# A change to a kernel

A Trainium2 kernel in raw Bass. Each change is traced through the code before it is run; then its result is given, and at the end why.

## The inputs

From the reference program:

~~~python
kernel_name = 'mk_xattn_ffn_d1_seqx_r4_418a57'
~~~

The reference program's inputs, by name, type and shape:

~~~text
x: float32 [16, 256, 512]
ctx_2048: float32 [16, 256, 512]
L0_ffn_w_gate: float32 [2048, 512]
L0_ffn_w_up: float32 [2048, 512]
L0_ffn_w_down: float32 [512, 2048]
~~~

## The kernel

This version passes the check below. Parts that the changes do not touch are left out, as marked.

~~~python
from collections import namedtuple
from contextlib import ExitStack
import concourse.bass as bass
from concourse import mybir
F32 = mybir.dt.float32
F32R = mybir.dt.float32r
BF16 = mybir.dt.bfloat16
F16 = mybir.dt.float16
ALU = mybir.AluOpType
ACT = mybir.ActivationFunctionType
AX = mybir.AxisListType
P = 128
HEADS, HD = 16, 32
EPS = 1e-5
SCALE = HD ** -0.5
NEG = -3.0e38
P_SCALE = 2.0 ** 15
VP = HD + 1
T_PAIR = 4
H_PAIR = 2 * HEADS
FILLS = H_PAIR // 4
LAG_T, LAG_V = 1, 3
PT = 3
TICKS = H_PAIR + 6
MM_TICK = {4: 15, 2: 13}
STACK_INC = 16 * 3
USES = FILLS + T_PAIR
Step = namedtuple("Step", "heads batches y_tiles fed")
FIRST = Step(range(HEADS, H_PAIR), 2, (2, 3), ())
SECOND = Step(range(H_PAIR), 2, (0, 1, 2, 3), (2, 3))
MIDDLE = Step(range(H_PAIR), 2, (0, 1, 2, 3), (0, 1, 2, 3))
LAST_HEADS = Step(range(HEADS), 0, (0, 1), (0, 1, 2, 3))
LAST = Step(range(0), -1, (), (0, 1))
INPUT_STATS = {(9, 2): (1, 0), (10, 1): (1, 1), (25, 2): (2, 0), (26, 1): (2, 1)}
INPUT_MOMENTS = {(10, 2): 1, (26, 2): 2}
INPUT_RSTD = INPUT_MOMENTS
INPUT_NORM = {(11, 1): 1, (27, 1): 2}
VALUES_1 = {(2, 1): (0, 1), (12, 1): (1, 0), (18, 1): (1, 1), (28, 1): (2, 0)}
VALUES_2 = {(t + 1, 2): which for (t, _), which in VALUES_1.items()}
VALUES_3 = {(t + 2, 0): which for (t, _), which in VALUES_1.items()}
Y_STATS = {(18, 2): 0, (19, 2): 1, (34, 1): 2, (34, 2): 3}
Y_MOMENTS = {(20, 0): 0, (34, 2): 1}
Y_RSTD = Y_MOMENTS
Y_NORM = {(30, 1): 0, (32, 1): 1, (35, 0): 2, (35, 2): 3}
Y_TURNED = {(31, 0): 0, (33, 0): 1, (35, 2): 2, (36, 1): 3}
Y_SPLIT = {(36, 2): 0, (37, 0): 1, (37, 1): 2, (37, 2): 3}
Y_SPLIT_SECOND = {(34, 1): 0, (35, 0): 1, (36, 0): 2, (36, 1): 3}
W_BUFFERS = 6
GU_LO, DN_LO = 3, 2
PIECES_READ = 33
LO_MADE = (34, 2)
def feed_forward_order(h_tiles, groups, kd, tiles):
    per, steps = h_tiles // groups, 3 * kd
    piece = steps // len(tiles)
    def down(g, tile):
        return [("down", g, tile, c) for c in range(3 * per)]
    order = []
    for j in range(h_tiles):
        order += [("gate", j, 0, c) for c in range(steps)]
        for n, tile in enumerate(tiles):
            if j % per == 0 and j > 0:
                order += down(j // per - 1, tile)
            order += [("up", j, 0, c) for c in range(piece * n, piece * (n + 1))]
    assert per == 2 and len(tiles) in (2, 4)
    together = [(n, c) for n in range(3) for c in range(3)]
    together += [(0, 3), (0, 4), (1, 3), (1, 4), (2, 3), (0, 5), (2, 4), (1, 5), (2, 5)]
    order += [("down", groups - 1, tiles[n], c) for n, c in together if n < len(tiles)]
    for tile in tiles[3:]:
        order += down(groups - 1, tile)
    return order
def build(nc, x, ctx, gu_w, dn_w, out):
    batches, seq, dim = x.shape
    h_tiles = gu_w.shape[0]
    kd = dim // P
    groups = dn_w.shape[0]
    per = h_tiles // groups
    pairs = batches // 2
    assert seq == 2 * P and dim == HEADS * HD == 4 * P and batches % 2 == 0 and per == 2
    orders = {tiles: feed_forward_order(h_tiles, groups, kd, tiles) for tiles in (SECOND.fed, MIDDLE.fed, LAST.fed)}
    def part_of(tiles, n):
        m = MM_TICK[len(tiles)]
        t = min(n // m, TICKS - 1)
        return t, min((n - m * t) // (m // 3), 2)
# ... lines 84 to 90 left out
    out_pair = out[1:batches - 1].rearrange("(i b) (t p) d -> i p (b t) d", b=2, p=P)
    out_batch = out.rearrange("b (t p) d -> b p t d", p=P)
    x_batch = x.rearrange("b (t p) d -> b p t d", p=P)
    ctx_batch = ctx.rearrange("b (t p) d -> b p t d", p=P)
    with ExitStack() as stack:
        def sb(name, shape, dt=F32):
            return stack.enter_context(nc.sbuf_tensor(name, shape, dt))
        def ps(name, shape=(P, 512), dt=F32):
            return stack.enter_context(nc.psum_tensor(name, list(shape), dt))
        def sem(name):
            return stack.enter_context(nc.semaphore(name))
        gu_hi = sb("gu_hi", [P, h_tiles, 2, kd, P], F32R)
        dn_hi = sb("dn_hi", [P, h_tiles, dim], F32R)
        gu_raw = sb("gu_raw", [P, 2 * kd * P])
        dn_raw = sb("dn_raw", [P, per, dim])
        gu_lo = sb("gu_lo", [P, GU_LO, 2, kd, P], F32R)
        dn_lo = sb("dn_lo", [P, DN_LO, per, dim], F32R)
        gu_lo_dram = nc.dram_tensor("gu_lo_dram", (h_tiles, P, 2 * kd * P), F32, kind="Internal").ap()
        dn_lo_dram = nc.dram_tensor("dn_lo_dram", (groups, P, per, dim), F32, kind="Internal").ap()
        yt_hi = sb("yt_hi", [P, kd, T_PAIR * P], F32R)
        yt_lo = sb("yt_lo", [P, kd, T_PAIR * P], F32R)
        h_hi = sb("h_hi", [P, per, T_PAIR * P], F32R)
        h_lo = sb("h_lo", [P, per, T_PAIR * P], F32R)
        h_full = sb("h_full", [P, 2, T_PAIR * P])
        x_pairs = sb("x_pairs", [P, 2, T_PAIR, dim])
        x_in = sb("x_in", [P, 2, dim])
        ctx_in = sb("ctx_in", [P, 2, dim])
        split = sb("split", [P, 4, 2 * P], F32R)
        stacks = sb("stacks", [P, 2, 4, 2, 2 * P], F32R)
        v_parts = sb("v_parts", [P, 2, HEADS, 3, VP], BF16)
        probs = sb("probs", [P, 2, 3 * P])
        p_parts = sb("p_parts", [P, PT, 2, 3 * P], F16)
        pt = sb("pt", [P, PT, 6, P], F16)
        v_rest = sb("v_rest", [P, 2, HEADS // 2, HD])
        heads_out = sb("heads_out", [P, 2, 4, VP])
        quotient = sb("quotient", [P, 2, 4])
        y_in = sb("y_in", [P, dim])
        neg_max = sb("neg_max", [P, 2, 2])
        in_stats, y_stats = sb("in_stats", [P, 2, 6]), sb("y_stats", [P, 2, 6])
        in_moments, y_moments = sb("in_moments", [P, 2, 2]), sb("y_moments", [P, T_PAIR, 2])
        in_var, y_var = sb("in_var", [P, 2]), sb("y_var", [P, T_PAIR])
        in_rstd, y_rstd = sb("in_rstd", [P, 2]), sb("y_rstd", [P, T_PAIR])
        minus_half = sb("minus_half", [P, 2])
        mask = sb("mask", [P, 2 * P])
        ident = sb("ident", [P, P])
        gate_ps, up_ps = ps("gate_ps"), ps("up_ps")
        down_ps = [ps("down_ps0"), ps("down_ps1")]
        score_ps, pt_ps, pv_ps, turn_ps = ps("score_ps"), ps("pt_ps"), ps("pv_ps"), ps("turn_ps")
        y_ps = (turn_ps, score_ps, pt_ps, pv_ps)
        x_in_loaded, ctx_loaded, x_att_loaded = sem("x_in_loaded"), sem("ctx_loaded"), sem("x_att_loaded")
        out_stored = sem("out_stored")
        gu_loaded, gu_spare_loaded, dn_loaded = sem("gu_loaded"), sem("gu_spare_loaded"), sem("dn_loaded")
        gu_lo_stored = [sem("gu_lo_even_stored"), sem("gu_lo_odd_stored")]
        dn_lo_stored = sem("dn_lo_stored")
        gu_lo_loaded = [sem(f"gu_lo_loaded{n}") for n in range(GU_LO)]
        dn_lo_loaded = [sem(f"dn_lo_loaded{n}") for n in range(DN_LO)]
        w_loaded = [sem(f"w_loaded{n}") for n in range(W_BUFFERS)]
        stack_loaded = [[sem(f"stack_loaded{b}{j}") for j in range(4)] for b in range(2)]
        pt_loaded = [sem(f"pt_loaded{n}") for n in range(PT)]
        scores_done, pv_done, turned = sem("scores_done"), sem("pv_done"), sem("turned")
        gate_done, up_done, down_done = sem("gate_done"), sem("up_done"), sem("down_done")
        masked, p_lo_done, pv_reduced = sem("masked"), sem("p_lo_done"), sem("pv_reduced")
        pt_done = sem("pt_done")
        quotient_done, heads_scaled, x_att_added = sem("quotient_done"), sem("heads_scaled"), sem("x_att_added")
        in_stats_done, in_moments_done, in_var_done, in_normed = (
            sem("in_stats_done"), sem("in_moments_done"), sem("in_var_done"), sem("in_normed"))
        y_stats_done, y_moments_done, y_var_done, y_normed = (
            sem("y_stats_done"), sem("y_moments_done"), sem("y_var_done"), sem("y_normed"))
        turn_lo_done = sem("turn_lo_done")
        gate_free, up_free, down_free = sem("gate_free"), sem("up_free"), sem("down_free")
# ... lines 161 to 170 left out
        def heads(i, t):
            return H_PAIR * i + t - HEADS
        first_dma = 2 * H_PAIR - HEADS
        assert first_dma % PT == 0
        def on_pe(step):
            return step in (FIRST, SECOND)
        def turns(n):
            return 16 * ((n - first_dma) // PT + 1)
        def fills(i, g):
            return FILLS * i + g - FILLS // 2
        def stack_count(i, g):
            return STACK_INC * (FILLS // 2 * (i - 1) + g // 2 + 1)
        def direct(i, g):
            return isinstance(i, int) and i == 0 and g < FILLS
        def split_into(i, g):
            return stacks[:, g % 2, 0:2].rearrange("p h q n -> p (h q) n") if direct(i, g) else split[:]
        def batch(i, b):
            return 2 * i + b - 1
        def tokens(i, tile):
            return T_PAIR * i + tile - T_PAIR // 2
        def none(count):
            return isinstance(count, int) and count <= 0
        def sums(i, k, tile, step):
            before = 0 if isinstance(i, int) and i == 1 else groups * (T_PAIR * (i - 1) - T_PAIR // 2)
            return before + len(step.fed) * k + tile - step.fed[0]
        def row(array, i):
            if isinstance(i, int):
                return array[i]
            names = "abcd"[:len(array.shape) - 1]
            return array[bass.ds(i, 1)].rearrange(f"z {' '.join(names)} -> (z a) {' '.join(names[1:])}")
        def fill_at(t, step):
            if t % 4 == 0 and t in step.heads and t // 4 + 1 <= (3 if step is LAST_HEADS else FILLS):
                return t // 4 + 1
        def filled_at(i, t, step):
            g = fill_at(t, step)
            return None if g is None or direct(i, g) else g
        def fill_use(i, g):
            return g - FILLS // 2 if isinstance(i, int) and i == 0 else USES * i + g - USES // 2
        def y_use(i, tile, step):
            return fill_use(i, 4 if step is LAST_HEADS else FILLS + 1) + tile - step.y_tiles[0]
        def last_y_split(i):
            if isinstance(i, int) and i == pairs + 1:
                return y_use(pairs, 1, LAST_HEADS) + 1
            return fill_use(i, 1)
        def y_split_at(t, part, step):
            tile = (Y_SPLIT_SECOND if step is SECOND else Y_SPLIT).get((t, part))
            return tile if tile in step.y_tiles else None
        def down_bank(a, tile, step):
            n = tile - step.fed[0]
            if a == groups - 1 and n >= 2:
                return (up_ps, down_ps[0])[n - 2]
            return down_ps[n % 2]
        def gates_ended(t, part, step):
            before = (t, part - 1) if part else (t - 1, 2)
            return [a for kind, a, _ in ends[step.fed].get(before, []) if kind == "gate"]
        def attended(i):
            return x_pairs[:, i % 2]
        def fed_x(i):
            return x_pairs[:, (i - 1) % 2]
        def columns(step):
            return slice(P * step.fed[0], P * (step.fed[-1] + 1))
        pieces = h_tiles + groups
        w_buffers = [gu_raw[:]] + [
            b.rearrange("p t d -> p (t d)") for b in (dn_raw[:], attended(1)[:, 0:2], attended(1)[:, 2:4], h_full[:], attended(0)[:, 0:2])]
        assert len(w_buffers) == W_BUFFERS
        def pieces_at(t):
            return [n for n in range(pieces) if t == FIRST.heads[0] + 2 * n // 3]
        def raw_gu(j):
            if j % 2 == 1:
                return fed_x(1)[:, 0:2].rearrange("p t d -> p (t d)"), gu_spare_loaded, 16 * (j // 2 + 1)
            return gu_raw[:], gu_loaded, 16 * (j // 2 + 1)
        def gu_lo_use(i, j):
            n = h_tiles * (i - 2) + j
            return n % GU_LO, 16 * (n // GU_LO + 1)
        def dn_lo_use(i, k):
            n = groups * (i - 2) + k
            return n % DN_LO, 16 * (n // DN_LO + 1)
        def gu_lo_buffer(i, j):
            return j % 2 if i == 1 else gu_lo_use(i, j)[0]
        def dn_lo_buffer(i, k):
            return 0 if i == 1 else dn_lo_use(i, k)[0]
        def flat(weights):
            return weights.rearrange("p u k n -> p (u k n)")
        def hi_weights(n):
            if n < h_tiles:
                return gu_hi[:, n].rearrange("p u k n -> p (u k n)")
            return dn_hi[:, per * (n - h_tiles):per * (n - h_tiles + 1)].rearrange("p h d -> p (h d)")
        def fill_from(engine, i, g, j):
            for r, parts in enumerate((slice(0, 3, 2), slice(0, 4, 3), slice(1, 3, 1))):
                engine.dma_start(stacks[HD * r:HD * r + HD, g % 2, j, :, :].bitcast(F32),
                                 split[HD * j:HD * j + HD, parts, :].bitcast(F32)).then_inc(stack_loaded[g % 2][j], 16)
        @block.sync
        def _(sp):
            def load_batch(i, b):
                n = batch(i, b)
                if not none(n):
                    sp.wait_ge(turned, fill_use(i, 4 * b))
                    sp.sem_inc(sp_passed, 1)
                    sp.wait_ge(v_ready, 2 * n)
                    sp.sem_inc(sp_passed, 1)
                sp.dma_start(x_in[:], row(x_batch, n)).then_inc(x_in_loaded, 16)
                sp.dma_start(ctx_in[:], row(ctx_batch, n)).then_inc(ctx_loaded, 16)
            def fill_stack(i, g):
                sp.wait_ge(turn_lo_done, fill_use(i, g) + 1)
                sp.sem_inc(sp_passed, 1)
                if not none(fills(i, g - 1)):
                    sp.wait_ge(scores_done, heads(i, 4 * (g - 1)))
                fill_from(sp, i, g, 0)
            def load_gu(j):
                buffer, loaded, _ = raw_gu(j)
                sp.dma_start(buffer, gu_w[j].rearrange("p u k n -> p (u k n)")).then_inc(loaded, 16)
            def load_dn(k):
                sp.dma_start(dn_raw[:], dn_w[k]).then_inc(dn_loaded, 16)
            def keep_gu_lo(j):
                sp.wait_ge(gu_lo_done, j + 1)
                sp.dma_start(gu_lo_dram[j], flat(gu_lo[:, j % 2].bitcast(F32))).then_inc(gu_lo_stored[j % 2], 16)
            def keep_dn_lo(k):
                sp.wait_ge(dn_lo_done, k + 1)
                sp.dma_start(dn_lo_dram[k], dn_lo[:, 0].bitcast(F32)).then_inc(dn_lo_stored, 16)
            def load_gu_lo(n):
                if n >= h_tiles * (pairs):
                    return
                i, j = 2 + n // h_tiles, n % h_tiles
                if n == 0:
                    for stored in gu_lo_stored:
                        sp.wait_ge(stored, 16 * (h_tiles // 2))
# ... lines 297 to 317 left out
            def load_x(i, step):
                if i > 1:
                    sp.wait_ge(out_stored, 16 * (tokens(i - 2, T_PAIR - 1) + 1))
                    sp.sem_inc(sp_passed, 1)
                tiles = slice(step.y_tiles[0], step.y_tiles[-1] + 1)
                if len(step.y_tiles) == 2:
                    source = x_batch[0 if step is FIRST else batches - 1]
                else:
                    source = row(x_pair, i - 1)
                sp.dma_start(attended(i)[:, tiles], source).then_inc(x_att_loaded, 16)
            def turn_probs(i, t):
                n = heads(i, t)
                sp.wait_ge(p_lo_done, n + 1)
                if n >= PT:
                    sp.wait_ge(pv_done, n - PT + 1)
                sp.dma_start_transpose(pt[:, n % PT], p_parts[:, n % PT].rearrange("p a n -> p (a n)")
                                       ).then_inc(pt_loaded[n % PT], 16)
            def attention(i, t, step):
                if t - 1 in step.heads and not on_pe(step):
                    turn_probs(i, t - 1)
                if t == 8 and step.batches >= 1:
                    load_batch(i, 1)
                if t == 24 and step.batches == 2:
                    load_batch(i, 2)
                if filled_at(i, t - 1, step) is not None:
                    fill_stack(i, filled_at(i, t - 1, step))
                if filled_at(i, t - 2, step) is not None:
                    fill_from(sp, i, filled_at(i, t - 2, step), 1)
            def feed_forward(i, t, step):
                for part in range(3):
                    for kind, a, b in ends[step.fed].get((t, part), []):
                        if kind == "up" and step is SECOND:
# ... lines 350 to 355 left out
                            if a + 1 == h_tiles:
                                load_gu_lo(1)
                                load_gu_lo(2)
                        if kind == "up" and step is not SECOND:
                            load_gu_lo(h_tiles * (i - 2) + a + GU_LO)
                        if kind == "down" and b == step.fed[-1] and step is SECOND:
# ... lines 362 to 365 left out
                            if a + 1 == groups:
                                load_dn_lo(0)
                                load_dn_lo(1)
                        if kind == "down" and b == step.fed[-1] and step is not SECOND:
                            load_dn_lo(groups * (i - 2) + a + DN_LO)
            def store(i, step):
                if len(step.fed) == 2:
                    target = out_batch[0 if step is SECOND else batches - 1]
                else:
                    target = row(out_pair, i - 2)
                for tile in step.fed:
                    sp.wait_ge(down_free, 2 + sums(i, groups - 1, tile, step) + 1)
                    sp.sem_inc(sp_passed, 1)
                    sp.dma_start(target[:, tile - step.fed[0], :], fed_x(i)[:, tile, :]).then_inc(out_stored, 16)
                if step is LAST:
                    sp.wait_ge(out_stored, 16 * (tokens(i - 1, step.fed[-1]) + 1))
                    sp.sem_inc(sp_passed, 1)
# ... lines 383 to 397 left out
            def run(i, step):
                late = 1
                for t in range(TICKS):
                    if t == 3 and step is not LAST:
                        load_x(i, step)
                    attention(i, t, step)
                    if t >= late:
                        feed_forward(i, t - late, step)
                for t in range(TICKS - late, TICKS):
                    feed_forward(i, t, step)
                store(i, step)
# ... lines 409 to 414 left out
        def _(pe):
            def turn_qk(i, g):
# ... lines 417 to 419 left out
                if g == 1:
                    pe.wait_ge(turn_lo_done, fill_use(0, FILLS) + 1 if isinstance(i, int) and i == 1 else
                               y_use(i - 1, 0, MIDDLE) + 1)
                elif not none(fill_use(i, g)):
                    pe.wait_ge(turn_lo_done, fill_use(i, g))
                c = (g % 4) * P
# ... lines 426 to 430 left out
            def scores(i, t):
                if direct(i, t // 4):
                    pe.wait_ge(turn_lo_done, fill_use(i, t // 4) + 1)
                else:
                    pe.wait_ge(stack_loaded[t // 4 % 2][t % 4], stack_count(i, t // 4))
                if not none(heads(i, t)):
                    pe.wait_ge(masked, 2 * heads(i, t))
                if t == 0 and not (isinstance(i, int) and i == 1):
                    pe.wait_ge(turn_lo_done, y_use(i - 1, 1, MIDDLE) + 1)
                if direct(i, t // 4):
                    s = split_into(i, t // 4)[HD * (t % 4):HD * (t % 4 + 1)]
                    for tile in range(2):
                        for n, (q, k) in enumerate(((0, 2), (0, 3), (1, 2))):
# ... lines 444 to 446 left out
                    return
                s = stacks[0:3 * HD, t // 4 % 2, t % 4]
                for tile in range(2):
                    mm = pe.matmul(score_ps[:, tile * 2 * P:(tile + 1) * 2 * P],
                                   s[:, 0, tile * P:(tile + 1) * P], s[:, 1, :], start=True, stop=True)
                mm.then_inc(scores_done, 1)
            def turn_probs(i, t):
                n = heads(i, t)
                pe.wait_ge(exp_done, 2 * n + 2)
                if n:
                    pe.wait_ge(p_lo_done, n)
                for k in range(3):
                    mm = pe.transpose(pt_ps[:, k * P:(k + 1) * P], probs[:, t % 2, k * P:(k + 1) * P], ident[:])
                mm.then_inc(pt_done, 1)
            def values(i, t):
                if t % 8 == 0:
                    pe.wait_ge(v_ready, 2 * batch(i, 0) + t // 8 + 1)
# ... lines 464 to 466 left out
                else:
                    pe.wait_ge(pt_loaded[n % PT], turns(n))
                if not none(heads(i, t)):
                    pe.wait_ge(pv_reduced, heads(i, t))
                for tile, blocks in enumerate((((0, 0),), ((1, 0), (2, 1)))):
                    for n, (b, keys) in enumerate(blocks):
                        for part in range(2):
                            mm = pe.matmul(pv_ps[:, tile * 3 * VP:(tile + 1) * 3 * VP],
                                           pt[:, heads(i, t) % PT, 3 * part + b],
                                           v_parts[:, keys, t % HEADS].rearrange("p a v -> p (a v)"),
# ... lines 477 to 479 left out
            def turn_y(i, tile, step):
                pe.wait_ge(y_normed, tokens(i, tile) + 1)
                if tile == 0:
                    pe.wait_ge(turn_lo_done, y_use(i, tile, step))
                for k in range(kd):
                    mm = pe.transpose(y_ps[tile][:, k * P:(k + 1) * P],
                                      y_in[:, k * P:(k + 1) * P], ident[:])
                mm.then_inc(turned, 1)
# ... lines 488 to 532 left out
            def run(i, step):
                for t in range(FIRST.heads[0] if step is FIRST else 0, TICKS):
                    for part in range(3):
                        if part == 0 and t in step.heads:
                            scores(i, t)
                        if part == 0 and fill_at(t, step) is not None:
                            turn_qk(i, fill_at(t, step))
                        if part == 1 and on_pe(step) and t - LAG_T in step.heads:
                            turn_probs(i, t - LAG_T)
                        if part == 1 and t - LAG_V in step.heads:
                            values(i, t - LAG_V)
                        if Y_TURNED.get((t, part)) in step.y_tiles:
                            turn_y(i, Y_TURNED[t, part], step)
                        if step.fed and (t, part) == (0, 0):
                            pe.wait_ge(turn_lo_done, last_y_split(i))
                        if step.fed:
                            for n in range(len(orders[step.fed])):
                                if part_of(step.fed, n) == (t, part):
                                    product(i, n, step)
# ... lines 552 to 562 left out
        def _(dve):
            def input_stats(i, b, tile):
                dve.wait_ge(x_in_loaded, 16 * batch(i, b) + 16)
                dve.bn_stats(in_stats[:, tile, :], x_in[:, tile, :]).then_inc(in_stats_done, 1)
            def input_moments(i, b):
                n = batch(i, b)
                dve.wait_ge(in_stats_done, 2 * n + 2)
                dve.sem_inc(dve_passed, 1)
                for tile in range(2):
                    dve.bn_aggr(in_moments[:, tile, :], in_stats[:, tile, :]).then_inc(in_moments_done, 1)
                dve.wait_ge(in_moments_done, 2 * n + 2)
                dve.tensor_scalar(in_var[:], in_moments[:, :, 1], EPS, None, ALU.add).then_inc(in_var_done, 1)
            def input_norm(i, b):
                dve.wait_ge(in_rstd_done, batch(i, b) + 1)
                for tile in range(2):
                    dve.tensor_scalar(x_in[:, tile, :], x_in[:, tile, :], in_moments[:, tile, 0:1],
                                      in_rstd[:, tile:tile + 1], ALU.subtract, ALU.mult).then_inc(in_normed, 1)
            def y_stats_of(i, tile):
                if tile % 2 == 0:
                    dve.wait_ge(x_att_added, fills(i, 2 * tile + 4))
                dve.bn_stats(y_stats[:, tile % 2, :], attended(i)[:, tile, :]).then_inc(y_stats_done, 1)
            def y_moments_of(i, half):
                dve.wait_ge(y_stats_done, tokens(i, 2 * half) + 2)
                dve.sem_inc(dve_passed, 1)
                for tile in range(2):
                    dve.bn_aggr(y_moments[:, 2 * half + tile, :], y_stats[:, tile, :]).then_inc(y_moments_done, 1)
                dve.wait_ge(y_moments_done, tokens(i, 2 * half) + 2)
                dve.tensor_scalar(y_var[:, 2 * half:2 * half + 2], y_moments[:, 2 * half:2 * half + 2, 1],
                                  EPS, None, ALU.add).then_inc(y_var_done, 1)
            def y_norm(i, tile, step):
                if tile % 2 == 0:
                    dve.wait_ge(y_rstd_done, batch(i, tile // 2) + 1)
                if tile != step.y_tiles[0]:
                    dve.wait_ge(turned, y_use(i, tile, step))
                dve.tensor_scalar(y_in[:], attended(i)[:, tile, :], y_moments[:, tile, 0:1],
                                  y_rstd[:, tile:tile + 1], ALU.subtract, ALU.mult).then_inc(y_normed, 1)
            def mask_scores(i, t):
                dve.wait_ge(scores_done, heads(i, t) + 1)
                n = heads(i, t) - 2
                if n >= first_dma:
                    dve.wait_ge(p_lo_done, n + 1)
                elif n >= 0:
                    dve.wait_ge(pt_done, n + 1)
                dve.sem_inc(dve_passed, 1)
                for tile, (lo, hi, m) in enumerate(((0, P, P), (P, 3 * P, 0))):
                    dve.tensor_tensor_reduce(probs[:, t % 2, lo:hi], score_ps[:, tile * 2 * P:tile * 2 * P + hi - lo],
                                             mask[:, m:], -SCALE, -NEG, ALU.add, ALU.min,
                                             neg_max[:, t % 2, tile:tile + 1]).then_inc(masked, 1)
            def split_qk_lo(i, g):
                use = fill_use(i, g)
                dve.wait_ge(turn_hi_done, use + 1)
                parts = split_into(i, g)
                dve.tensor_tensor(parts[:, 1:4:2, :], turn_ps[:].rearrange("p (a n) -> p a n", a=2),
                                  parts[:, 0:4:2, :].bitcast(F32), ALU.subtract).then_inc(turn_lo_done, 1)
            def split_y_lo(i, tile, step):
                dve.wait_ge(turn_hi_done, y_use(i, tile, step) + 1)
                cols = slice(tile * P, (tile + 1) * P)
                dve.tensor_tensor(yt_lo[:, :, cols], y_ps[tile][:].rearrange("p (k n) -> p k n", k=kd),
                                  yt_hi[:, :, cols].bitcast(F32), ALU.subtract).then_inc(turn_lo_done, 1)
            def split_probs_lo(i, t):
                dve.wait_ge(p_hi_done, heads(i, t) + 1)
                n = heads(i, t)
                if n < first_dma:
                    dve.scalar_tensor_tensor(out=pt[:, n % PT, 3:6].rearrange("p a n -> p (a n)"), in0=pt_ps[:, 0:3 * P],
                                             scalar=P_SCALE, in1=pt[:, n % PT, 0:3].rearrange("p a n -> p (a n)"),
                                             op0=ALU.mult, op1=ALU.subtract).then_inc(p_lo_done, 1)
                    return
                dve.scalar_tensor_tensor(out=p_parts[:, heads(i, t) % PT, 1, :], in0=probs[:, t % 2], scalar=P_SCALE,
                                         in1=p_parts[:, heads(i, t) % PT, 0, :], op0=ALU.mult, op1=ALU.subtract
                                         ).then_inc(p_lo_done, 1)
            def collect_head(i, t):
                dve.wait_ge(pv_done, heads(i, t) + 1)
                if t % 4 == 0 and not none(heads(i, t)):
                    dve.wait_ge(x_att_added, fills(i, t // 4))
                dve.tensor_reduce(heads_out[:, :, t % 4, :],
                                  pv_ps[:, 0:6 * VP].rearrange("p (q a v) -> p q v a", q=2, a=3),
                                  AX.X, ALU.add).then_inc(pv_reduced, 1)
                if t % 4 < 3:
                    return
                g = t // 4
                dve.wait_ge(pv_reduced, heads(i, t) + 1)
                dve.reciprocal(quotient[:], heads_out[:, :, :, HD]).then_inc(quotient_done, 1)
                dve.wait_ge(quotient_done, fills(i, g) + 1)
                dve.tensor_tensor(heads_out[:, :, :, 0:HD], heads_out[:, :, :, 0:HD],
                                  quotient[:].unsqueeze(3).broadcast_to([P, 2, 4, HD]), ALU.mult
                                  ).then_inc(heads_scaled, 1)
                if g == 0 or none(fills(i, g)):
                    dve.wait_ge(x_att_loaded, 16 * i + 16)
                dve.wait_ge(heads_scaled, fills(i, g) + 1)
                xs = attended(i)[:, 2 * (g // 4):2 * (g // 4) + 2, (g % 4) * P:(g % 4 + 1) * P].rearrange(
                    "p q (h d) -> p q h d", h=4)
                dve.tensor_tensor(xs, xs, heads_out[:, :, :, 0:HD], ALU.add).then_inc(x_att_added, 1)
            def gated(i, j, step):
                n = h_tiles * (i - 1) + j
                dve.wait_ge(tanh_done, n + 1)
                hf = h_full[:, j % 2, columns(step)]
                dve.scalar_tensor_tensor(out=hf, in0=hf, scalar=1.0, in1=gate_ps[:, columns(step)], op0=ALU.add, op1=ALU.mult
                                         ).then_inc(gate_free, 1)
            def hidden(i, j, step):
                n = h_tiles * (i - 1) + j
                dve.wait_ge(up_done, n + 1)
                dve.wait_ge(gate_free, n + 2)
                hf = h_full[:, j % 2, columns(step)]
                dve.scalar_tensor_tensor(out=hf, in0=hf, scalar=0.5, in1=up_ps[:, columns(step)], op0=ALU.mult, op1=ALU.mult
                                         ).then_inc(up_free, 1)
            def add_down(i, k, tile, step):
                n = sums(i, k, tile, step)
                dve.wait_ge(down_done, n + 1)
                if k:
                    dve.wait_ge(down_free, 2 + n - len(step.fed) + 1)
                x = fed_x(i)[:, tile, :]
                dve.tensor_tensor(x, x, down_bank(k, tile, step)[:], ALU.add
                                  ).then_inc(down_free, 1)
            def weights_hi(n):
                dve.wait_ge(w_loaded[n % W_BUFFERS], 16 * (n // W_BUFFERS) + 16)
                dve.tensor_copy(hi_weights(n), w_buffers[n % W_BUFFERS]).then_inc(w_hi_done[1], 1)
            def run(i, step):
                for t in range(FIRST.heads[0] if step is FIRST else 0, TICKS):
                    for part in range(3):
                        if step is FIRST and part == 2:
                            for n in pieces_at(t):
                                if n % 2 == 1:
                                    weights_hi(n)
                        if part == 0 and t in step.heads:
                            mask_scores(i, t)
                        if part == 1 and fill_at(t, step) is not None:
                            split_qk_lo(i, fill_at(t, step))
                        if part == 2 and t - (LAG_T if on_pe(step) else 0) in step.heads:
                            split_probs_lo(i, t - (LAG_T if on_pe(step) else 0))
                        for j in gates_ended(t, part, step):
                            gated(i, j, step)
                        if part == 1 and t - LAG_V in step.heads:
                            collect_head(i, t - LAG_V)
                        if (t, part) in INPUT_STATS and INPUT_STATS[t, part][0] <= step.batches:
                            input_stats(i, *INPUT_STATS[t, part])
                        if INPUT_MOMENTS.get((t, part), 3) <= step.batches:
                            input_moments(i, INPUT_MOMENTS[t, part])
                        if INPUT_NORM.get((t, part), 3) <= step.batches:
                            input_norm(i, INPUT_NORM[t, part])
                        if Y_STATS.get((t, part)) in step.y_tiles:
                            y_stats_of(i, Y_STATS[t, part])
                        if (t, part) in Y_MOMENTS and 2 * Y_MOMENTS[t, part] in step.y_tiles:
                            y_moments_of(i, Y_MOMENTS[t, part])
                        if Y_NORM.get((t, part)) in step.y_tiles:
                            y_norm(i, Y_NORM[t, part], step)
                        for kind, a, b in ends[step.fed].get((t, part), []):
                            if kind == "up":
                                hidden(i, a, step)
                            if kind == "down":
                                add_down(i, a, b, step)
                            if step is MIDDLE and (kind, a, b) == ("down", groups - 1, 0):
                                split_y_lo(i, T_PAIR - 1, step)
                        tile = y_split_at(t, part, step)
                        if tile is not None and not (step is MIDDLE and tile == T_PAIR - 1):
                            split_y_lo(i, tile, step)
            dve.sem_inc(gate_free, 1)
            dve.sem_inc(up_free, 1)
            dve.sem_inc(down_free, 2)
            for tile in range(2):
                input_stats(0, 1, tile)
            input_moments(0, 1)
            input_norm(0, 1)
            dve.wait_ge(consts_ready, 3)
            split_qk_lo(0, FIRST.heads[0] // 4)
            run(0, FIRST)
            run(1, SECOND)
            for i in range(2, pairs):
# ... lines 730 to 733 left out
        def _(act):
            def load_piece(n):
                if n >= W_BUFFERS:
                    act.wait_ge(w_hi_done[n % 2], (n - W_BUFFERS) // 2 + 1)
                source = (gu_w[n].rearrange("p u k n -> p (u k n)") if n < h_tiles else
                          dn_w[n - h_tiles].rearrange("p h d -> p (h d)"))
                act.dma_start(w_buffers[n % W_BUFFERS], source).then_inc(w_loaded[n % W_BUFFERS], 16)
            def exponentials(i, t):
                for tile, (lo, hi) in enumerate(((0, P), (P, 3 * P))):
                    act.wait_ge(masked, 2 * heads(i, t) + tile + 1)
                    p = probs[:, t % 2, lo:hi]
                    act.activation(p, p, ACT.Exp, bias=neg_max[:, t % 2, tile:tile + 1], scale=-1.0
                                   ).then_inc(exp_done, 1)
            def split_qk_hi(i, g):
                act.wait_ge(turned, fill_use(i, g) + 1)
                if direct(i, g):
                    if g >= FIRST.heads[0] // 4 + 2:
                        act.wait_ge(scores_done, heads(i, 4 * (g - 1)))
                elif not direct(i, g - 1):
                    for j in range(4):
                        act.wait_ge(stack_loaded[(g - 1) % 2][j], stack_count(i, g - 1))
                act.activation(split_into(i, g)[:, 0:4:2, :], turn_ps[:].rearrange("p (a n) -> p a n", a=2), ACT.Copy
                               ).then_inc(turn_hi_done, 1)
            def fill_stack(i, g):
                act.wait_ge(turn_lo_done, fill_use(i, g) + 1)
                if not none(fills(i, g - 1)):
                    act.wait_ge(scores_done, heads(i, 4 * (g - 1)))
                fill_from(act, i, g, 2)
            def split_y_hi(i, tile, step):
                act.wait_ge(turned, y_use(i, tile, step) + 1)
                if step.fed and tile == step.fed[0]:
                    act.wait_ge(up_done, h_tiles * i)
                act.activation(yt_hi[:, :, tile * P:(tile + 1) * P],
                               y_ps[tile][:].rearrange("p (k n) -> p k n", k=kd), ACT.Copy
                               ).then_inc(turn_hi_done, 1)
# ... lines 769 to 782 left out
            def values_first(i, b, half):
                n = batch(i, b)
                act.wait_ge(ctx_loaded, 16 * n + 16)
                if not none(n):
                    act.wait_ge(pv_done, HEADS * n - HEADS // 2 + 8 * half)
                h = slice(8 * half, 8 * half + 8)
                act.activation(v_parts[:, :, h, 0, 0:HD],
                               ctx_in[:].rearrange("p t (h d) -> p t h d", h=HEADS)[:, :, h, :], ACT.Copy
                               ).then_inc(v1_done, 1)
            def values_second(i, b, half):
                act.wait_ge(v_rest_done, 2 * batch(i, b) + half + 1)
                act.activation(v_parts[:, :, 8 * half:8 * half + 8, 1, 0:HD], v_rest[:], ACT.Copy
                               ).then_inc(v2_done, 1)
            def tanh(i, j, step):
                n = h_tiles * (i - 1) + j
                act.wait_ge(gate_done, n + 1)
                act.wait_ge(h_lo_done, n + 1)
                act.activation(h_full[:, j % 2, columns(step)], gate_ps[:, columns(step)], ACT.Tanh, scale=0.5).then_inc(tanh_done, 1)
            def split_h_hi(i, j, step):
                act.wait_ge(up_free, h_tiles * (i - 1) + j + 2)
                act.activation(h_hi[:, j % per, columns(step)], h_full[:, j % 2, columns(step)], ACT.Copy).then_inc(h_hi_done, 1)
            def weights_hi(n):
                act.wait_ge(w_loaded[n % W_BUFFERS], 16 * (n // W_BUFFERS) + 16)
                act.activation(hi_weights(n), w_buffers[n % W_BUFFERS], ACT.Copy).then_inc(w_hi_done[0], 1)
            def run(i, step):
                for t in range(FIRST.heads[0] if step is FIRST else 0, TICKS):
                    for part in range(3):
                        if part == 0 and fill_at(t, step) is not None:
                            split_qk_hi(i, fill_at(t, step))
                        if part == 1 and on_pe(step) and t - LAG_T in step.heads:
                            split_probs_hi(i, t - LAG_T)
                        if part == 1 and t in step.heads:
                            exponentials(i, t)
                            if not on_pe(step):
                                split_probs_hi(i, t)
                        if (t, part) in VALUES_1 and VALUES_1[t, part][0] <= step.batches:
                            values_first(i, *VALUES_1[t, part])
                        if (t, part) in VALUES_2 and VALUES_2[t, part][0] <= step.batches:
                            values_second(i, *VALUES_2[t, part])
                        if part == 2 and filled_at(i, t - 1, step) is not None:
                            fill_stack(i, filled_at(i, t - 1, step))
                        if part == 2 and filled_at(i, t - 2, step) is not None:
                            fill_from(act, i, filled_at(i, t - 2, step), 3)
                        if y_split_at(t, part, step) is not None:
                            split_y_hi(i, y_split_at(t, part, step), step)
                        for kind, a, b in ends[step.fed].get((t, part), []):
                            if kind == "gate":
                                tanh(i, a, step)
                            if kind == "up":
                                split_h_hi(i, a, step)
                        if step is FIRST and part == 2:
                            for n in pieces_at(t):
                                if n % 2 == 0:
                                    weights_hi(n)
                            for n in pieces_at(t - 1):
                                if n + W_BUFFERS < pieces:
                                    load_piece(n + W_BUFFERS)
# ... lines 840 to 851 left out
        def _(pool):
            def input_rstd(i, b):
                pool.wait_ge(in_var_done, batch(i, b) + 1)
                pool.tensor_tensor(in_rstd[:], in_var[:], minus_half[:], ALU.pow).then_inc(in_rstd_done, 1)
            def y_rstd_of(i, half):
                pool.wait_ge(y_var_done, batch(i, half) + 1)
                tiles = slice(2 * half, 2 * half + 2)
                pool.tensor_tensor(y_rstd[:, tiles], y_var[:, tiles], minus_half[:], ALU.pow).then_inc(y_rstd_done, 1)
            def values_rest(i, b, half):
                h = slice(8 * half, 8 * half + 8)
                pool.wait_ge(v1_done, 2 * batch(i, b) + half + 1)
                if not none(2 * batch(i, b) + half):
                    pool.wait_ge(v_ready, 2 * batch(i, b) + half)
                pool.tensor_tensor(v_rest[:], ctx_in[:].rearrange("p t (h d) -> p t h d", h=HEADS)[:, :, h, :],
                                   v_parts[:, :, h, 0, 0:HD], ALU.subtract).then_inc(v_rest_done, 1)
            def values_third(i, b, half):
                pool.wait_ge(v2_done, 2 * batch(i, b) + half + 1)
                h = slice(8 * half, 8 * half + 8)
                pool.tensor_tensor(v_parts[:, :, h, 2, 0:HD], v_rest[:], v_parts[:, :, h, 1, 0:HD],
                                   ALU.subtract).then_inc(v_ready, 1)
            def split_h_lo(i, j, step):
                pool.wait_ge(h_hi_done, h_tiles * (i - 1) + j + 1)
                pool.tensor_tensor(h_lo[:, j % per, columns(step)], h_full[:, j % 2, columns(step)],
                                   h_hi[:, j % per, columns(step)].bitcast(F32), ALU.subtract).then_inc(h_lo_done, 1)
            def weights_gu_lo(j):
                raw, loaded, count = raw_gu(j)
                pool.wait_ge(loaded, count)
                pool.tensor_tensor(flat(gu_lo[:, j % 2]), raw, flat(gu_hi[:, j].bitcast(F32)), ALU.subtract
                                   ).then_inc(gu_lo_done, 1)
            def weights_dn_lo(k):
                pool.wait_ge(dn_loaded, 16 * (k + 1))
                pool.tensor_tensor(dn_lo[:, 0], dn_raw[:], dn_hi[:, per * k:per * (k + 1)].bitcast(F32), ALU.subtract
                                   ).then_inc(dn_lo_done, 1)
            def run(i, step):
                for t in range(FIRST.heads[0] if step is FIRST else 0, TICKS):
                    for part in range(3):
                        if (t, part) in VALUES_1 and VALUES_1[t, part][0] <= step.batches:
                            values_rest(i, *VALUES_1[t, part])
                        if (t, part) in VALUES_3 and VALUES_3[t, part][0] <= step.batches:
                            values_third(i, *VALUES_3[t, part])
                        if INPUT_RSTD.get((t, part), 3) <= step.batches:
                            input_rstd(i, INPUT_RSTD[t, part])
                        if (t, part) in Y_RSTD and 2 * Y_RSTD[t, part] in step.y_tiles:
                            y_rstd_of(i, Y_RSTD[t, part])
                        for kind, a, b in ends[step.fed].get((t, part), []):
                            if kind == "up":
                                split_h_lo(i, a, step)
                                if step is SECOND and a + 2 < h_tiles:
                                    pool.wait_ge(up_done, a + 1)
                                    pool.wait_ge(gu_lo_stored[a % 2], 16 * (a // 2 + 1))
                                    weights_gu_lo(a + 2)
                            if kind == "down" and b == step.fed[-1] and step is SECOND and a + 1 < groups:
                                pool.wait_ge(down_done, sums(i, a, b, step) + 1)
                                pool.wait_ge(dn_lo_stored, 16 * (a + 1))
                                weights_dn_lo(a + 1)
                        if step is FIRST and (t, part) == LO_MADE:
                            pool.wait_ge(w_hi_done[0], pieces // 2)
                            pool.wait_ge(w_hi_done[1], pieces // 2)
                            weights_gu_lo(0)
                            weights_gu_lo(1)
                            weights_dn_lo(0)
            pool.sem_inc(h_lo_done, 2)
            pool.memset(minus_half[:], -0.5)
            pool.memset(ident[:], 0.0).then_inc(zeroed, 1)
            pool.memset(mask[:], 0.0).then_inc(zeroed, 1)
            pool.wait_ge(zeroed, 2)
            pool.affine_select(out=ident[:], in_=ident[:], compare_op=ALU.not_equal, fill=1.0, base=0,
                               pattern=[[-1, P]], channel_multiplier=1).then_inc(consts_ready, 1)
            pool.affine_select(out=mask[:, P:], in_=mask[:, P:], compare_op=ALU.is_ge, fill=NEG, base=0,
                               pattern=[[-1, P]], channel_multiplier=1).then_inc(consts_ready, 1)
            pool.memset(v_parts[:, :, :, 0, HD], 1.0).then_inc(consts_ready, 1)
            input_rstd(0, 1)
            values_rest(0, 1, 0)
            pool.memset(v_parts[:, :, :, 1:3, HD], 0.0).then_inc(consts_ready, 1)
            values_third(0, 1, 0)
            run(0, FIRST)
# ... lines 928 to 932 left out
def kernel(x, ctx_2048, L0_ffn_w_gate, L0_ffn_w_up, L0_ffn_w_down):
# ... lines 934 to 945 left out
    args = [nc.dram_tensor(n, a.shape, mybir.dt.from_np(a.dtype), kind="ExternalInput").ap()
            for n, a in arrays.items()]
    out = nc.dram_tensor("out_dram", x.shape, F32, kind="ExternalOutput").ap()
# ... lines 949 to 952 left out
~~~

## The check

Each version is built for the chip and then run in the instruction-level simulator with its race detector on. The run must end, and the outputs must be finite and agree with the reference within bounds. A version can fail by a data race, a semaphore race, a deadlock, NaN or inf, wrong values, a read of memory that it has not written, or a refusal by the build. The simulator fills memory that was never written with NaN and refuses most reads of bytes that still belong to an earlier tile.

## Change 1, to the kernel above

~~~diff
--- before.py
+++ after.py
@@ -38,8 +38,8 @@
 VALUES_1 = {(2, 1): (0, 1), (12, 1): (1, 0), (18, 1): (1, 1), (28, 1): (2, 0)}
 VALUES_2 = {(t + 1, 2): which for (t, _), which in VALUES_1.items()}
 VALUES_3 = {(t + 2, 0): which for (t, _), which in VALUES_1.items()}
-Y_STATS = {(18, 2): 0, (19, 2): 1, (34, 1): 2, (34, 2): 3}
-Y_MOMENTS = {(20, 0): 0, (34, 2): 1}
+Y_STATS = {(21, 0): 0, (21, 1): 1, (34, 1): 2, (34, 2): 3}
+Y_MOMENTS = {(22, 0): 0, (34, 2): 1}
 Y_RSTD = Y_MOMENTS
 Y_NORM = {(30, 1): 0, (32, 1): 1, (35, 0): 2, (35, 2): 3}
 Y_TURNED = {(31, 0): 0, (33, 0): 1, (35, 2): 2, (36, 1): 3}
@@ -122,8 +122,8 @@
         p_parts = sb("p_parts", [P, PT, 2, 3 * P], F16)
         pt = sb("pt", [P, PT, 6, P], F16)
         v_rest = sb("v_rest", [P, 2, HEADS // 2, HD])
-        heads_out = sb("heads_out", [P, 2, 4, VP])
-        quotient = sb("quotient", [P, 2, 4])
+        heads_out = sb("heads_out", [P, 2, 2, 4, VP])
+        quotient = sb("quotient", [P, 2, 2, 4])
         y_in = sb("y_in", [P, dim])
         neg_max = sb("neg_max", [P, 2, 2])
         in_stats, y_stats = sb("in_stats", [P, 2, 6]), sb("y_stats", [P, 2, 6])
@@ -259,6 +259,21 @@
             for r, parts in enumerate((slice(0, 3, 2), slice(0, 4, 3), slice(1, 3, 1))):
                 engine.dma_start(stacks[HD * r:HD * r + HD, g % 2, j, :, :].bitcast(F32),
                                  split[HD * j:HD * j + HD, parts, :].bitcast(F32)).then_inc(stack_loaded[g % 2][j], 16)
+        def ends_batch_last(step, g):
+            return g == step.heads[-1] // 4
+        def add_heads(engine, i, g):
+            n = fills(i, g)
+            values = heads_out[:, n % 2, :, :, 0:HD]
+            engine.wait_ge(quotient_done, n + 1)
+            if n:
+                engine.wait_ge(x_att_added, n)
+            engine.tensor_tensor(values, values, quotient[:, n % 2].unsqueeze(3).broadcast_to([P, 2, 4, HD]), ALU.mult
+                                 ).then_inc(heads_scaled, 1)
+            engine.wait_ge(x_att_loaded, 16 * i + 16)
+            engine.wait_ge(heads_scaled, n + 1)
+            xs = attended(i)[:, 2 * (g // 4):2 * (g // 4) + 2, (g % 4) * P:(g % 4 + 1) * P].rearrange(
+                "p q (h d) -> p q h d", h=4)
+            engine.tensor_tensor(xs, xs, values, ALU.add).then_inc(x_att_added, 1)
         @block.sync
         def _(sp):
             def load_batch(i, b):
@@ -630,28 +645,21 @@
                 dve.scalar_tensor_tensor(out=p_parts[:, heads(i, t) % PT, 1, :], in0=probs[:, t % 2], scalar=P_SCALE,
                                          in1=p_parts[:, heads(i, t) % PT, 0, :], op0=ALU.mult, op1=ALU.subtract
                                          ).then_inc(p_lo_done, 1)
-            def collect_head(i, t):
+            def collect_head(i, t, step):
                 dve.wait_ge(pv_done, heads(i, t) + 1)
-                if t % 4 == 0 and not none(heads(i, t)):
-                    dve.wait_ge(x_att_added, fills(i, t // 4))
-                dve.tensor_reduce(heads_out[:, :, t % 4, :],
+                n = fills(i, t // 4)
+                if t % 4 == 0 and n >= 2:
+                    dve.wait_ge(x_att_added, n - 1)
+                dve.tensor_reduce(heads_out[:, n % 2, :, t % 4, :],
                                   pv_ps[:, 0:6 * VP].rearrange("p (q a v) -> p q v a", q=2, a=3),
                                   AX.X, ALU.add).then_inc(pv_reduced, 1)
                 if t % 4 < 3:
                     return
                 g = t // 4
                 dve.wait_ge(pv_reduced, heads(i, t) + 1)
-                dve.reciprocal(quotient[:], heads_out[:, :, :, HD]).then_inc(quotient_done, 1)
-                dve.wait_ge(quotient_done, fills(i, g) + 1)
-                dve.tensor_tensor(heads_out[:, :, :, 0:HD], heads_out[:, :, :, 0:HD],
-                                  quotient[:].unsqueeze(3).broadcast_to([P, 2, 4, HD]), ALU.mult
-                                  ).then_inc(heads_scaled, 1)
-                if g == 0 or none(fills(i, g)):
-                    dve.wait_ge(x_att_loaded, 16 * i + 16)
-                dve.wait_ge(heads_scaled, fills(i, g) + 1)
-                xs = attended(i)[:, 2 * (g // 4):2 * (g // 4) + 2, (g % 4) * P:(g % 4 + 1) * P].rearrange(
-                    "p q (h d) -> p q h d", h=4)
-                dve.tensor_tensor(xs, xs, heads_out[:, :, :, 0:HD], ALU.add).then_inc(x_att_added, 1)
+                dve.reciprocal(quotient[:, n % 2], heads_out[:, n % 2, :, :, HD]).then_inc(quotient_done, 1)
+                if ends_batch_last(step, g):
+                    add_heads(dve, i, g)
             def gated(i, j, step):
                 n = h_tiles * (i - 1) + j
                 dve.wait_ge(tanh_done, n + 1)
@@ -692,7 +700,7 @@
                         for j in gates_ended(t, part, step):
                             gated(i, j, step)
                         if part == 1 and t - LAG_V in step.heads:
-                            collect_head(i, t - LAG_V)
+                            collect_head(i, t - LAG_V, step)
                         if (t, part) in INPUT_STATS and INPUT_STATS[t, part][0] <= step.batches:
                             input_stats(i, *INPUT_STATS[t, part])
                         if INPUT_MOMENTS.get((t, part), 3) <= step.batches:
@@ -885,6 +893,9 @@
             def run(i, step):
                 for t in range(FIRST.heads[0] if step is FIRST else 0, TICKS):
                     for part in range(3):
+                        if part == 1 and t - LAG_V in step.heads and (t - LAG_V) % 4 == 3:
+                            if not ends_batch_last(step, (t - LAG_V) // 4):
+                                add_heads(pool, i, (t - LAG_V) // 4)
                         if (t, part) in VALUES_1 and VALUES_1[t, part][0] <= step.batches:
                             values_rest(i, *VALUES_1[t, part])
                         if (t, part) in VALUES_3 and VALUES_3[t, part][0] <= step.batches:
~~~

### Trace

1. The diff, in order.
   - `Y_STATS` and `Y_MOMENTS` (and `Y_RSTD`, the same dict) move tiles 0 and 1 to (21,0) and (21,1), and half 0 to (22,0).
   - `heads_out` becomes `[P,2,2,4,VP]` and `quotient` becomes `[P,2,2,4]`, two slots each.
   - `ends_batch_last` and `add_heads` are new and touch `heads_out`, `quotient`, `x_pairs`, `quotient_done`, `heads_scaled`, `x_att_added` and `x_att_loaded`.
   - `collect_head` takes `step`, uses slot `n % 2`, waits `x_att_added` n-1, and calls `add_heads(dve, ...)` only for a step's last group.
   - The GpSimd `run` calls `add_heads(pool, ...)` at part 1 for the other groups.

2. Space. The product counts fit `h_tiles` = 16: 16·24 + 8·24 = 576, against 15·38 = 570 with the last tick taking the rest. That value is inferred, since `kernel` is partly left out. The large tensors (weights, `yt`, `h`, `x`, `stacks`, `split`) come to 200704 bytes. `v_parts` 6336, `probs` 3072, `p_parts` 4608, `pt` 4608, `v_rest` 2048, `heads_out` 2112, `quotient` 64, `y_in` 2048, small arrays about 216, and `mask` with `ident` 1536 bring it to 227352. The old total is 226264, already above 208 KiB, so this build does not reserve the full descriptor scratch. The active size that the Trainium skill's SBUF page gives is 224 KiB = 229376 bytes, which leaves 2024. Growth is 1088 bytes, so it fits unless padding or a hidden reserve takes the rest.

3. Operands on GpSimd. Values is `[P,2,4,32]` with steps 132, 33 and 1; the quotient has a zero last step; `xs` has steps 512, 32 and 1. All are fp32 in SBUF with three free dims, and none is in PSUM. `unsqueeze(3)` on `quotient[:, n % 2]` of shape `[P,2,4]` gives the right axis. The operands are legal.

4. Which engine takes which fill? fills(i,g) = 8i+g-4. FIRST: g 4..7, n 0..3; GpSimd takes 0, 1, 2 at ticks 22, 26, 30 and VectorE takes 3 at (34,1). SECOND: n 4..11; GpSimd takes 4..10 at ticks 6 to 30 and VectorE takes 11. LAST_HEADS: `heads[-1] // 4` = 3, so VectorE takes g = 3 at (18,1). Both sides use the same predicate, so each fill is added exactly once.

5. Does GpSimd read `heads_out` before all four heads are in it? VectorE runs `dve.wait_ge(pv_reduced, heads(i, t) + 1)` before the reciprocal, whose completion raises `quotient_done`. GpSimd waits `quotient_done` n+1, so all four reductions and the reciprocal have landed.

6. Can VectorE overwrite a slot still in use? Fill n writes slot n % 2, last used by n-2. At its first head, `dve.wait_ge(x_att_added, n - 1)` needs fills 0..n-2 added. For n = 2 it waits 1, so fill 0 is done; for n = 4 it waits 3, so fills 0..2 are done; n = 0 and 1 have virgin slots. The reciprocal into `quotient` comes later in the same fill, so it is covered too.

7. The counters now have two incrementers. `add_heads` n starts with `engine.wait_ge(x_att_added, n)`, so fill 4 on GpSimd cannot raise `heads_scaled` or `x_att_added` until VectorE's fill 3 has completed both. Its second wait, `heads_scaled` n+1, can be met only by its own multiply. The same wait separates the in-place multiply from the add, which covers the GpSimd page's warning that consecutive Pool instructions are no barrier. Increments stay in one order.

8. `x_att_loaded` is now awaited at every group, where before it was at the first only. Could a later load confuse the count 16i+16? `load_x` for i+1 ≥ 2 waits `out_stored` for all of step i's fed tiles, which need the final `add_down` on VectorE. SECOND's product 479 falls at tick 36, after (34,1), so VectorE's fill 11 comes first, and that fill waited for GpSimd's fill 10. `load_x(1)` has no such wait, but SP first runs `fill_stack(1, 1)` at tick 1, which waits `turn_lo_done` ≥ fill_use(1,1)+1 = 8, raised by VectorE in SECOND at (0,1). VectorE passed fill 3 in FIRST before that. The counts are not ambiguous.

9. Do the statistics read finished rows? Tile 0 at (21,0) waits `x_att_added` ≥ fills(i,4), that is all of g 0..3, the last added on GpSimd at (18,1). Tile 1 follows on the same strict FIFO. Tiles 2 and 3 wait fills(i,8), and VectorE's own fill is issued earlier in (34,1), because `collect_head` precedes the `Y_STATS` test. FIRST has only tiles 2 and 3, LAST_HEADS only 0 and 1. Moments at (22,0) wait `y_stats_done`, and `y_norm` is at (30,1). While GpSimd adds to tiles 2 and 3, `y_norm` reads tiles 0 and 1, so those accesses are disjoint.

10. Cycles. GpSimd at (t,1) waits for VectorE's reciprocal at (t,1), hence for PE `values` at (t,1), which comes before that part's products. Earlier products need `split_h_lo` calls that GpSimd placed in earlier parts. `tanh` needs the `h_lo` of two gates before. In the other direction VectorE waits for GpSimd with slack: first head of n at tick 4g+3 against the add of n-2 at 4g-2; (34,1) against (30,1); (21,0) against (18,1).

11. Value splits. `values_rest` at (18,1) now sits behind the add of g = 3. Head 24 needs its result at tick 27, and head 15, which that add awaits, uses an older half. `input_rstd` at (10,2) follows the add at (10,1), and `input_norm` needs it at (11,1). In SECOND, `weights_gu_lo` waits on SP, which runs one tick late and waits for VectorE of the previous tick; that in turn needs GpSimd from at least two ticks before. The printed lines form no cycle. `feed_forward`, `load_gu_lo` and `values` are partly left out and are not guessed at.

12. Removed waits. VectorE no longer waits `quotient_done` and `heads_scaled` for the moved groups. Its next reduction uses the other slot, and step 6 covers reuse. No later VectorE instruction reads the moved rows before the waits of step 9. Arithmetic is the same multiply and add in fp32.

13. Weighing. No certain fault was found. The riskiest new access is GpSimd's in-place work on a slot that VectorE will reduce into again, closed by `dve.wait_ge(x_att_added, n - 1)`; the shared counters are closed by `engine.wait_ge(x_att_added, n)`. What remains is the thin space margin and the lines left out. The forecast is a pass.

Verdict before the run: it passes the check (chance of passing: 82 in 100).

### Result

The version passed the check. It also gave the right result on a Trainium2 chip.

## Why change 1 passed

A near version failed with a semaphore race:

~~~text
SemaphoreRace: DVE (I-12104) increments semaphore 143:heads_scaled from 3 to 4 and is not ordered after Pool (I-20231)'s wait for it >= 3, which can be met by Pool (I-20227) (incremented it to 3) and also by this update: on hardware the wait may pass after either.
~~~

From that version to this one:

~~~diff
--- before.py
+++ after.py
@@ -266,9 +266,9 @@
             values = heads_out[:, n % 2, :, :, 0:HD]
             engine.wait_ge(quotient_done, n + 1)
+            if n:
+                engine.wait_ge(x_att_added, n)
             engine.tensor_tensor(values, values, quotient[:, n % 2].unsqueeze(3).broadcast_to([P, 2, 4, HD]), ALU.mult
                                  ).then_inc(heads_scaled, 1)
             engine.wait_ge(x_att_loaded, 16 * i + 16)
-            if n:
-                engine.wait_ge(x_att_added, n)
             engine.wait_ge(heads_scaled, n + 1)
             xs = attended(i)[:, 2 * (g // 4):2 * (g // 4) + 2, (g % 4) * P:(g % 4 + 1) * P].rearrange(
~~~

The risk is `heads_scaled`: two engines now raise it, VectorE for a step's last group and GpSimd for the others. `engine.wait_ge(heads_scaled, n + 1)` is sound only if no later fill's multiply on the other engine can count towards it.

The near version placed `engine.wait_ge(x_att_added, n)` after the multiply. VectorE's multiply for fill 3 then waited for its own `quotient_done` 4 and, at the fill's first head, for `x_att_added` 2, which covers fills 0 and 1; neither says anything of GpSimd's fill 2. The message names exactly that: the DVE increment from 3 to 4 is not ordered after Pool's wait for 3, which Pool's own increment or the DVE update could meet. Had DVE's increment come first, Pool's add could have started before its in-place multiply finished; that interleaving is not run.

In this version the wait stands before the multiply. VectorE's fill 3 multiplies only after `x_att_added` reaches 3. GpSimd's fill 2 add raises that third count, and the add begins only after the `heads_scaled` wait. The increment to 4 therefore follows the wait for 3, and the same chain holds at every handover.

Behind the message stands a rule: an increment that another engine's wait does not count, but that could meet it, must be ordered after that wait, or after the increments that the wait counted. Slot reuse is closed separately by `dve.wait_ge(x_att_added, n - 1)`.

The trace in hindsight. The forecast was right, and step 7 decided it: it named the two incrementers and the wait placed before the multiply. Its words "starts with" are loose: the `quotient_done` wait comes first in `add_heads`, and the `heads_scaled` wait is the last of four, which does not change the argument. It argued from GpSimd's fill 4 after VectorE's fill 3; the near run failed at the other handover, VectorE's fill 3 after GpSimd's fill 2, which the same line orders.

Step 9 is false where it says "the last added on GpSimd at (18,1)" without limit: in `LAST_HEADS`, g = 3 is the step's last group and VectorE adds it, as step 4 says. The wait covers both.

Step 2's byte totals recount correctly; the result settles its doubt over 2024 spare bytes. Step 2 inferred 16 tiles from a count; steps 10 and 11 leaned partly on left-out product and SP lines. The pass settles that no deadlock occurs here.

To carry over. When work that raises a shared semaphore is split between two engines, check that each engine's increment, not only its later write, is ordered after the other engine's last wait on that semaphore, or after the increments that this wait counted.
